# Reordering of the accumulator clear and the sort evacuation ahead of the first graph hop, with a rename and removal of unused declarations

A Trainium2 kernel in raw Bass, reviewed for correctness before it was run.

## The reference

~~~python
import numpy as np
import jax
import jax.numpy as jnp
def _softmax(x, axis=-1):
    return jax.nn.softmax(x, axis=axis)
def _gelu(x):
    return jax.nn.gelu(x, approximate=True)
def _silu(x):
    return jax.nn.silu(x)
def _sigmoid(x):
    return jax.nn.sigmoid(x)
def _layernorm(x, axis=-1, eps=1e-05):
    m = jnp.mean(x, axis=axis, keepdims=True)
    v = jnp.var(x, axis=axis, keepdims=True)
    return (x - m) / jnp.sqrt(v + eps)
def _scatter_add(tgt, idx, src, axis=0):
    return tgt.at[idx].add(src)
def _segment_sum(src, seg, n):
    return jax.ops.segment_sum(src, seg, n)
kernel_name = 'mk_gnn_ffn_d2_gnn_r32_ca5d2a'
def setup_inputs(seed: int=0):
    np.random.seed(seed)
    _w = jnp.asarray
    def _rec_inputs():
        import jax
        import jax.numpy as jnp
        _gk = jax.random.key(seed)
        x = -0.0002117 + 1 * jax.random.normal(jax.random.fold_in(_gk, 1), (3125, 256), jnp.float32)
        src = jax.random.randint(jax.random.fold_in(_gk, 2), (50000,), 0, 3125, jnp.int32)
        dst = jnp.minimum((3125 * jax.random.uniform(jax.random.fold_in(_gk, 3), (50000,)) ** 2.0).astype(jnp.int32), 99999)
        _o = jnp.argsort(dst, stable=True)
        src = src[_o]
        dst = dst[_o]
        edge_weight = jax.random.uniform(jax.random.fold_in(_gk, 13), (50000,), jnp.float32, 0.0, 1)
        return (x, src, dst, edge_weight)
    x, src, dst, edge_weight = _rec_inputs()
    def _L0_gnn_setup():
        import jax, jax.numpy as jnp
        import numpy as np
        N_NODES = 3125
        N_EDGES = 100000
        D_IN = 256
        D_OUT = 256
        key = jax.random.key(seed)
        k1, k2, k3, k4, k5 = jax.random.split(key, 5)
        x = jax.random.normal(k1, (N_NODES, D_IN), dtype=jnp.float32)
        limit = float(np.sqrt(6.0 / (D_IN + D_OUT)))
        weight = jax.random.uniform(k2, (D_IN, D_OUT), dtype=jnp.float32, minval=-limit, maxval=limit)
        edge_val = jax.random.uniform(k3, (N_EDGES,), dtype=jnp.float32)
        edge_row = jax.random.randint(k4, (N_EDGES,), 0, N_NODES, dtype=jnp.int32)
        edge_col = jax.random.randint(k5, (N_EDGES,), 0, N_NODES, dtype=jnp.int32)
        return {'x': x, 'weight': weight, 'edge_val': edge_val, 'edge_row': edge_row, 'edge_col': edge_col}
    _L0_gnn_all = _L0_gnn_setup()
    _L0_gnn_in = {k: v for k, v in _L0_gnn_all.items() if k in ('weight',)}
    del _L0_gnn_all
    def _L0_ffn_setup():
        import jax, jax.numpy as jnp
        import numpy as np
        N_EXPERTS = 8
        TOP_K = 2
        key = jax.random.key(seed)
        ks = jax.random.split(key, 5)
        B, T, C, E, H = (8, 64, 256, 8, 682)
        scale = 1.0 / np.sqrt(C)
        return {'x': jax.random.normal(ks[0], (B, T, C), dtype=jnp.float32), 'router_w': jax.random.normal(ks[1], (E, C), dtype=jnp.float32) * scale, 'w1': jax.random.normal(ks[2], (E, H, C), dtype=jnp.float32) * scale, 'w2': jax.random.normal(ks[3], (E, C, H), dtype=jnp.float32) * (1.0 / np.sqrt(H)), 'w3': jax.random.normal(ks[4], (E, H, C), dtype=jnp.float32) * scale}
    _L0_ffn_all = _L0_ffn_setup()
    _L0_ffn_in = {k: v for k, v in _L0_ffn_all.items() if k in ('router_w', 'w1', 'w2', 'w3')}
    del _L0_ffn_all
    def _L1_gnn_setup():
        import jax, jax.numpy as jnp
        import numpy as np
        N_NODES = 50000
        N_EDGES = 25000
        N_FEAT = 256
        N_CLASSES = 256
        K_HOPS = 2
        key = jax.random.key(seed)
        k1, k2, k3 = jax.random.split(key, 3)
        x = jax.random.normal(k1, (N_NODES, N_FEAT), dtype=jnp.float32)
        edge_index = jax.random.randint(k2, (2, N_EDGES), 0, N_NODES, dtype=jnp.int32)
        W = jax.random.normal(k3, (N_CLASSES, N_FEAT), dtype=jnp.float32) * 0.05
        b = jnp.zeros((N_CLASSES,), dtype=jnp.float32)
        return {'x': x, 'edge_index': edge_index, 'W': W, 'b': b}
    _L1_gnn_all = _L1_gnn_setup()
    _L1_gnn_in = {k: v for k, v in _L1_gnn_all.items() if k in ('W', 'b')}
    del _L1_gnn_all
    def _L1_ffn_setup():
        import jax, jax.numpy as jnp
        import numpy as np
        E = 8
        K = 2
        D = 256
        H = 512
        DOUT = 256
        EPS = 1e-05
        key = jax.random.key(seed)
        ks = jax.random.split(key, 9)
        s = 0.02
        return {'x': jax.random.normal(ks[0], (4, 256, D), jnp.float32), 'gamma': 1.0 + 0.05 * jax.random.normal(ks[1], (D,), jnp.float32), 'beta': 0.05 * jax.random.normal(ks[2], (D,), jnp.float32), 'Wr': 0.01 * jax.random.normal(ks[3], (D, E), jnp.float32), 'br': jnp.zeros((E,), jnp.float32), 'W1': s * jax.random.normal(ks[4], (E, D, H), jnp.float32), 'b1': s * jax.random.normal(ks[5], (E, H), jnp.float32), 'W2': s * jax.random.normal(ks[6], (E, H, DOUT), jnp.float32), 'b2': s * jax.random.normal(ks[7], (E, DOUT), jnp.float32)}
    _L1_ffn_all = _L1_ffn_setup()
    _L1_ffn_in = {k: v for k, v in _L1_ffn_all.items() if k in ('gamma', 'beta', 'Wr', 'br', 'W1', 'b1', 'W2', 'b2')}
    del _L1_ffn_all
    return {'x': x, 'src': src, 'dst': dst, 'edge_weight': edge_weight, 'L0_gnn_weight': _L0_gnn_in['weight'], 'L0_ffn_router_w': _L0_ffn_in['router_w'], 'L0_ffn_w1': _L0_ffn_in['w1'], 'L0_ffn_w2': _L0_ffn_in['w2'], 'L0_ffn_w3': _L0_ffn_in['w3'], 'L1_gnn_W': _L1_gnn_in['W'], 'L1_gnn_b': _L1_gnn_in['b'], 'L1_ffn_gamma': _L1_ffn_in['gamma'], 'L1_ffn_beta': _L1_ffn_in['beta'], 'L1_ffn_Wr': _L1_ffn_in['Wr'], 'L1_ffn_br': _L1_ffn_in['br'], 'L1_ffn_W1': _L1_ffn_in['W1'], 'L1_ffn_b1': _L1_ffn_in['b1'], 'L1_ffn_W2': _L1_ffn_in['W2'], 'L1_ffn_b2': _L1_ffn_in['b2']}
def reference(x, src, dst, edge_weight, L0_gnn_weight, L0_ffn_router_w, L0_ffn_w1, L0_ffn_w2, L0_ffn_w3, L1_gnn_W, L1_gnn_b, L1_ffn_gamma, L1_ffn_beta, L1_ffn_Wr, L1_ffn_br, L1_ffn_W1, L1_ffn_b1, L1_ffn_W2, L1_ffn_b2):
    import jax
    import jax.numpy as jnp
    def _L0_gnn_ref(x, weight, edge_val, edge_row, edge_col):
        import jax, jax.numpy as jnp
        import numpy as np
        N_NODES = 3125
        N_EDGES = 100000
        D_IN = 256
        D_OUT = 256
        support = x @ weight
        msgs = support[edge_col] * edge_val[:, None]
        out = jax.ops.segment_sum(msgs, edge_row, num_segments=N_NODES)
        return jax.nn.relu(out)
    def _L0_ffn_ref(x, router_w, w1, w2, w3):
        import jax, jax.numpy as jnp
        import numpy as np
        N_EXPERTS = 8
        TOP_K = 2
        B, T, C = x.shape
        flat = x.reshape(-1, C)
        logits = flat @ router_w.T
        probs = jax.nn.softmax(logits, axis=-1)
        topk_probs, topk_idx = jax.lax.top_k(probs, TOP_K)
        topk_probs = topk_probs / (jnp.sum(topk_probs, axis=-1, keepdims=True) + 1e-09)
        onehot = jax.nn.one_hot(topk_idx, N_EXPERTS, dtype=flat.dtype)
        gates = jnp.einsum('nk,nke->ne', topk_probs, onehot)
        h1 = jnp.einsum('nc,ehc->neh', flat, w1)
        h3 = jnp.einsum('nc,ehc->neh', flat, w3)
        h = jax.nn.silu(h1) * h3
        y = jnp.einsum('neh,ech->nec', h, w2)
        out = jnp.einsum('ne,nec->nc', gates, y)
        return out.reshape(B, T, C)
    def _L1_gnn_ref(x, edge_index, W, b):
        import jax, jax.numpy as jnp
        import numpy as np
        N_NODES = 50000
        N_EDGES = 25000
        N_FEAT = 256
        N_CLASSES = 256
        K_HOPS = 2
        n = x.shape[0]
        loop = jnp.arange(n, dtype=edge_index.dtype)
        row = jnp.concatenate([edge_index[0], loop])
        col = jnp.concatenate([edge_index[1], loop])
        deg = jax.ops.segment_sum(jnp.ones_like(col, dtype=x.dtype), col, num_segments=n)
        dinv = jnp.where(deg > 0, jax.lax.rsqrt(deg), jnp.zeros_like(deg))
        norm = dinv[row] * dinv[col]
        def hop(h, _):
            msg = h[row] * norm[:, None]
            h_new = jax.ops.segment_sum(msg, col, num_segments=n)
            return (h_new, None)
        h, _ = jax.lax.scan(hop, x, None, length=K_HOPS)
        logits = h @ W.T + b
        return jax.nn.log_softmax(logits, axis=1)
    def _L1_ffn_ref(x, gamma, beta, Wr, br, W1, b1, W2, b2):
        import jax, jax.numpy as jnp
        import numpy as np
        E = 8
        K = 2
        D = 256
        H = 512
        DOUT = 256
        EPS = 1e-05
        mu = jnp.mean(x, axis=-1, keepdims=True)
        var = jnp.mean(jnp.square(x - mu), axis=-1, keepdims=True)
        xn = (x - mu) * jax.lax.rsqrt(var + EPS) * gamma + beta
        logits = jnp.einsum('bsd,de->bse', xn, Wr) + br
        top_vals, top_idx = jax.lax.top_k(logits, K)
        w = jax.nn.softmax(top_vals, axis=-1)
        w_full = jnp.einsum('bsk,bske->bse', w, jax.nn.one_hot(top_idx, E, dtype=w.dtype))
        y = jnp.zeros(x.shape[:-1] + (DOUT,), x.dtype)
        for e in range(E):
            h = jax.nn.gelu(jnp.einsum('bsd,dh->bsh', xn, W1[e]) + b1[e], approximate=False)
            y_e = jnp.einsum('bsh,hd->bsd', h, W2[e]) + b2[e]
            y = y + y_e * w_full[..., e, None]
        return y
    edge_index = jnp.stack([src, dst])
    x = x + _L0_gnn_ref(_layernorm(x, axis=-1), L0_gnn_weight, edge_weight, src, dst)
    x = x + _L0_ffn_ref(_layernorm(x, axis=-1)[None], L0_ffn_router_w, L0_ffn_w1, L0_ffn_w2, L0_ffn_w3)[0]
    x = x + _L1_gnn_ref(_layernorm(x, axis=-1), edge_index, L1_gnn_W, L1_gnn_b)
    x = x + _L1_ffn_ref(_layernorm(x, axis=-1)[None], L1_ffn_gamma, L1_ffn_beta, L1_ffn_Wr, L1_ffn_br, L1_ffn_W1, L1_ffn_b1, L1_ffn_W2, L1_ffn_b2)[0]
    return x
_drawn_inputs = setup_inputs
def setup_inputs(seed=0):
    import zlib
    import numpy as np
    out = dict(_drawn_inputs(seed))
    spreads = {'L1_gnn_b': (0.0, 0.378), 'L1_ffn_br': (0.0, 0.8)}
    factors = {'L1_gnn_W': 2.725,
     'L1_ffn_gamma': 8.0,
     'L1_ffn_beta': 8.0,
     'L1_ffn_Wr': 6.012,
     'L1_ffn_W1': 5.227,
     'L1_ffn_b1': 38.25,
     'L1_ffn_W2': 5.057,
     'L1_ffn_b2': 63.539}
    for name, (base, spread) in spreads.items():
        noise = np.random.default_rng([zlib.crc32(name.encode()), seed]).standard_normal(out[name].shape)
        drawn = base * np.exp(spread * noise) if base else spread * noise
        out[name] = jnp.asarray(drawn.astype(out[name].dtype))
    for name, factor in factors.items():
        out[name] = (out[name] * factor).astype(out[name].dtype)
    return out
~~~

## The kernel before

This version passed the check below.

Parts that the change does not touch are left out, as marked.

~~~python
import concourse.bass as bass
from concourse import mybir
from contextlib import ExitStack
FP32 = mybir.dt.float32
FP16 = mybir.dt.float16
BF16 = mybir.dt.bfloat16
I32 = mybir.dt.int32
ALU = mybir.AluOpType
ACT = mybir.ActivationFunctionType
AX = mybir.AxisListType
P = 128
NODES, C = 3125, 256
EDGES = 50000
NT = 26
FULL = NODES // P
REST = NODES - FULL * P
ROWS = NT * P
NB = FULL + 1
EC = 392
ELAST = EDGES - (P - 1) * EC
PADKEY = NT * P
NCH = 416
RANK_AT = 6
GU = 16
HT = NCH // GU
CP = 176
SLOTS = P * NCH
MID = 1600
SU = 4
DU = 14
# ... lines 31 to 35 left out
TT = 56
TP = 4
FT = NT // TP
TR = NT - FT * TP
FIRST = 3
PRE = 4
GP = (EC // (TT // 2) - 2) // 2
EPS = 1e-5
BIG = 3.0e38
HALF = H0 // 2
CLAMPED = "table() limits the offsets to those of the last tile or expert before they are stored"
# ... lines 47 to 79 left out
def gnn_moe_program(nc, x_in, src, dst, edge_weight, w_gnn0, router0, w1_0, w2_0, w3_0,
                    w_gnn1, b_gnn1, gamma, beta, wr1, br1, w1_1, b1_1, w2_1, b2_1, out):
    ctx = ExitStack()
    with ctx:
        def sb(name, shape, dt=FP32):
            return ctx.enter_context(nc.sbuf_tensor(name, shape, dt))
        def sem(name):
            return ctx.enter_context(nc.semaphore(name))
        def dram(name, shape):
            return nc.dram_tensor(name, shape, FP32, kind="Internal").ap()
# ... lines 90 to 94 left out
        kept_t = dram("kept_t", (P, 4 * EC))
        y_t = [dram("y0_t", (TT * P, C)), dram("y1_t", (TT * P, C))]
        tables = [support_t, u1_t, u2_t]
        X = sb("X", [P, NT * C])
        A = sb("A", [P, NT * C])
        W = sb("W", [P, 34112])
        S = sb("S", [P, 6 * C])
        iota_f = sb("iota_f", [P, P])
        ident = sb("ident", [P, P])
        below = sb("below", [P, P])
        ones = sb("ones", [P, P])
        iota_h = sb("iota_h", [P, NCH], FP16)
        pcol = sb("pcol", [P, 1])
        low_s = [sb("low0", [P, NCH]), sb("low1", [P, NCH])]
        idx_s = [sb("idx0", [P, NCH], I32), sb("idx1", [P, NCH], I32)]
# ... lines 110 to 116 left out
        stats = S[:, 0:NT // 2 * 6].rearrange("p (t n) -> p t n", n=6)
        small = sb("small", [P, 192])
        istage = sb("istage", [P, 32], I32)
        pstage = sb("pstage", [P, 2, 14])
        x3 = X[:, :].rearrange("p (t c) -> p t c", c=C)
        a3 = A[:, :].rearrange("p (t c) -> p t c", c=C)
        ps = ctx.enter_context(nc.psum_tensor("ps", [P, 8, 512], FP32))
# ... lines 124 to 134 left out
        back0 = X[:, 0:3 * NCH].rearrange("p (t w) -> p t w", w=3)
        behind0 = X[0:NB, 6 * EC:6 * EC + NCH]
        K0 = GU * C + 4 * P
        kept = X[:, K0:K0 + 4 * EC]
# ... lines 139 to 141 left out
        ta1, tb1, pos1 = [S[:, k * EC:(k + 1) * EC] for k in range(3)]
        behind1 = S[0:NB, 0:NCH]
        oc = A[:, 0:SU * NCH // 2].bitcast(BF16).rearrange("p (s n) -> p s n", s=SU)
        LO = SU * NCH // 2
        Lh = A[:, LO:LO + SU * 2 * 64].bitcast(FP16).rearrange("p (s k n) -> p s k n", s=SU, k=2)
        LB = LO + SU * 2 * 64
# ... lines 148 to 150 left out
        ZW = NCH // 4
# ... lines 152 to 178 left out
        br_s = wslice(E8)
        rows1 = wslice(GU * C)
        oh1 = wslice(4 * P)
        rows0 = X[:, 0:GU * C]
        oh0 = X[:, GU * C:GU * C + 4 * P]
        hop_rows = [r.rearrange("p (g c) -> p g c", g=GU) for r in (rows0, rows1, rows1)]
        hop_oh = [r.rearrange("p (g c) -> p g c", g=4) for r in (oh0, oh1, oh1)]
        PA = 3072 + 2 * H0
        xn = [slots(A, PA), slots(A, 0), slots(rows1, 0), slots(A, 0)]
        xT = [slots(A, PA + TP * C), slots(A, TP * C), slots(rows1, TP * C), slots(A, TP * C)]
        inv_lane = [A[:, k * NB * 64:(k + 1) * NB * 64].bitcast(FP16).rearrange("p (t n) -> p t n", t=NB) for k in range(2)]
        INV = P
        inv_tile = [S[:, INV + k * NB * TT // 2:INV + (k + 1) * NB * TT // 2].bitcast(FP16).rearrange("p (t n) -> p t n", t=NB)
                    for k in range(2)]
        xs = A[:, 0:2 * C].rearrange("p (s c) -> p s c", s=2)
        fT = A[:, 512:512 + C]
        sil = A[:, 768:768 + H0]
        hh = A[:, 1450:1450 + H0]
        hT = A[:, 2132:2132 + H0C * P]
        ys = A[:, 2900:2900 + 2 * C].rearrange("p (s c) -> p s c", s=2)
        yg = A[:, 0:2 * TP * C].rearrange("p (s k c) -> p s k c", s=TP, k=2)
        keptA = A[:, 3412:3412 + 4 * EC]
        words1A = keptA[:, 0:2 * EC].rearrange("p (t w) -> p t w", w=2)
        place1A = keptA[:, 2 * EC:3 * EC].bitcast(I32)
        key1A = keptA[:, 3 * EC:4 * EC]
        back1 = A[:, 5000:5000 + 2 * NCH].rearrange("p (t w) -> p t w", w=2)
        R = 5100
        lg = A[:, R:R + NT * E8].rearrange("p (t e) -> p t e", e=E8)
        pr = A[:, R + 208:R + 416].rearrange("p (t e) -> p t e", e=E8)
        ta = A[:, R + 416:R + 624].rearrange("p (t e) -> p t e", e=E8)
        tb = A[:, R + 624:R + 832].rearrange("p (t e) -> p t e", e=E8)
        MS = A[:, R + 832:R + 832 + 2 * NT * E8].rearrange("p (e c) -> p e c", e=E8)
        v1 = A[:, R + 1248:R + 1248 + NT]
        v2 = A[:, R + 1274:R + 1274 + NT]
        v3 = A[:, R + 1300:R + 1300 + NT]
        fpos = A[:, R + 1326:R + 1326 + 2 * NT]
        ft1 = A[:, R + 1378:R + 1378 + 2 * NT]
        ft2 = A[:, R + 1430:R + 1430 + 2 * NT]
        run = A[:, TP * C:TP * C + 2 * NT * E8]
        wrev = A[:, R + 1482:R + 1490]
        v1b = A[:, R + 1490:R + 1490 + NT]
        gate = sb("gate", [P, 2, NT])
        gath_i = sb("gath_i", [P, 2, NT], I32)
        token_of = sb("token_of", [P, TT], I32)
        eoff = sb("eoff", [1, TT], I32)
        v_signal = small[0:1, 190:191]
        cnt = small[:, 0:26]
        incl = small[:, 32:58]
        padn = small[:, 64:90]
        init = small[:, 96:122]
        i1 = small[:, 128:154].bitcast(I32)
        i2 = small[:, 160:186].bitcast(I32)
        est = S[0:1, 0:TT]
        ecount = S[0:1, TT:2 * TT]
        const_ready = sem("const_ready")
        dve_step = sem("dve_step")
        act_step = sem("act_step")
        pool_step = sem("pool_step")
        x_half_loaded = [sem(f"x_half{h}_loaded") for h in range(2)]
        wg0_loaded = sem("wg0_loaded")
        edges_loaded = [sem("edges0_loaded"), sem("edges1_loaded")]
        sorted_zeroed = sem("sorted_zeroed")
        ranked = [sem("ranked0"), sem("ranked1")]
        placed = [[sem(f"placed{k}_{h}") for h in range(2)] for k in range(2)]
        placed_back = [sem("placed0_back"), sem("placed1_back")]
        kept_stored = sem("kept_stored")
        relu_added = sem("relu_added")
        xn_stored = [[sem(f"xn{m}_stored{h}") for h in range(2)] for m in range(2)]
        token_onehots = sem("token_onehots")
        token_mm = sem("token_mm")
        token_ready = sem("token_ready")
        kept_loaded = sem("kept_loaded")
        counted_onehot = sem("counted_onehot")
        edges_cleared = sem("edges_cleared")
        x_free = sem("x_free")
        raw_loaded = [sem(f"raw_w{k}_loaded") for k in (1, 3, 2)]
        raw_transposed = sem("raw_transposed")
        raw_copied = sem("raw_copied")
        gnn1_loaded = sem("gnn1_loaded")
        ffn1_loaded = sem("ffn1_loaded")
        small_mm_in = sem("small_mm_in")
        small_mm_out = sem("small_mm_out")
        x_reloaded = sem("x_reloaded")
        hops_added = [sem(f"hop{h}_added") for h in range(3)]
        hops_mm = [sem(f"hop{h}_mm") for h in range(3)]
        hops_oh = [sem(f"hop{h}_onehot") for h in range(3)]
        row_gathered = [sem(f"row_gathered{g}") for g in range(GU)]
        hop_table = [sem(f"hop{h}_table") for h in range(3)]
        hop_staged = [sem(f"hop{h}_staged") for h in range(3)]
        hop_start = [sem(f"hop{h}_start") for h in range(3)]
        sort_onehot = sem("sort_onehot")
        sort_onehot_plain = sem("sort_onehot_plain")
        sort_weighted = sem("sort_weighted")
        sort_mm = sem("sort_mm")
        sort_ready = [sem(f"sort{k}_ready") for k in range(2)]
        proj = [{n: sem(f"proj{k}_{n}") for n in ("xn", "tr", "xt", "mm", "ev")} for k in range(4)]
        support_out = [sem(f"support_out{s}") for s in range(2)]
        routed = sem("routed")
        wgT_ready = sem("wgT_ready")
        dve_to_act = sem("dve_to_act")
        act_to_dve = sem("act_to_dve")
        log_sum_ready = sem("log_sum_ready")
        ffn = [{n: sem(f"ffn{m}_{n}") for n in ("tx", "fT", "h", "act", "hh", "th", "hT", "y", "ys", "bias")} for m in range(2)]
        xs_loaded = [[sem(f"xs{m}_loaded{s}") for s in range(2)] for m in range(2)]
        ys_stored = [[sem(f"ys{m}_stored{s}") for s in range(2)] for m in range(2)]
        y_gathered = [[sem(f"y{m}_gathered{s}") for s in range(TP)] for m in range(2)]
        comb_used = [sem(f"comb{m}_used") for m in range(2)]
        out_done = sem("out_done")
        block = ctx.enter_context(nc.Block())
        NI = NT // 2
        def tile(ap3, t):
            if isinstance(t, int):
                return ap3[:, t, :]
            return ap3[:, bass.ds(t, 1), :].rearrange("p a c -> p (a c)")
        def col(ap2, t):
# ... lines 294 to 296 left out
        ON_DVE, ON_PE = (mybir.EngineType.DVE,), (mybir.EngineType.PE,)
# ... lines 298 to 306 left out
        def _(sp):
# ... lines 308 to 317 left out
            for k in range(2):
                w = 3 - k
                sp.dma_start(sorted_t[k][0:SLOTS, :].rearrange("(p n) w -> p (n w)", p=P).rearrange("p (n m) -> p n m", m=ZW),
                             zero.rearrange("p (a m) -> p a m", a=1).to_broadcast([P, 4 * w, ZW])
                             ).then_inc(sorted_zeroed, 16)
            def store_tiles(table, from_slots, ready, done):
                rows = table.rearrange("(t p) c -> p t c", p=P)
# ... lines 325 to 349 left out
            def mixture(m):
                yr = y_t[m].rearrange("(t p) c -> t p c", p=P)
                def store(q, s):
# ... lines 353 to 355 left out
                    sp.dma_start(row, ys[:, s, :]).then_inc(ys_stored[m][s], 16)
                with sp.Fori(0, TT // 2) as i:
                    for s in range(2):
                        store(2 * i + s, s)
# ... lines 360 to 363 left out
            sp.dma_start(back1, sorted_t[1][0:SLOTS, :].rearrange("(p n) w -> p n w", p=P)).then_inc(placed_back[1], 16)
            sp.wait_ge(ffn[0]["y"], TT)
            sp.dma_start(wgn, w_gnn1.rearrange("(m p) c -> p m c", p=P)).then_inc(gnn1_loaded, 16)
            sp.dma_start(bg, b_gnn1.rearrange("(a n) -> a n", a=1).to_broadcast([P, C])).then_inc(gnn1_loaded, 16)
# ... lines 368 to 372 left out
            for h in (1, 2):
                for half in range(2):
                    sp.wait_ge(hop_start[h], half + 1)
                    sp.dma_start(tables[h].rearrange("(t p) c -> p t c", p=P)[:, half * NI:(half + 1) * NI, :],
                                 a3[:, half * NI:(half + 1) * NI, :]).then_inc(hop_table[h], 16)
# ... lines 378 to 395 left out
            sp.wait_ge(out_done, 16 * (FT + 1))
            sp.wait_ge(sorted_zeroed, 32)
            for s in range(2):
                sp.wait_ge(support_out[s], stores_of(s))
                for m in range(2):
                    sp.wait_ge(ys_stored[m][s], 16 * TT // 2)
                    sp.wait_ge(xn_stored[m][s], stores_of(s))
            for h in (1, 2):
                sp.wait_ge(hop_table[h], 32)
        @block.gpsimd
        def _(pool):
            pool.iota(iota_f[:, :], [[1, P]], base=0, channel_multiplier=0, allow_small_or_imprecise_dtypes=True).then_inc(pool_step, 1)
            pool.iota(iota_h[:, :], [[1, NCH]], base=0, channel_multiplier=0, allow_small_or_imprecise_dtypes=True).then_inc(pool_step, 1)
            pool.iota(pcol[:, :], [[0, 1]], base=0, channel_multiplier=1, allow_small_or_imprecise_dtypes=True).then_inc(pool_step, 1)
            pch = Chain(pool, pool_step)
            pch.n = 3
# ... lines 412 to 444 left out
            def mixture_rows(m):
# ... lines 446 to 448 left out
                def turn(i):
# ... lines 450 to 453 left out
                    for s in range(2):
# ... lines 455 to 460 left out
                        if m == 0:
                            place_group(1, place1A, words1A, i * 2 * GP + (PRE * 2 * (GP + 1) + GP * s), s, GP,
                                        i * (16 * GP) + 16 * PRE * (GP + 1))
                pch.loop(TT // 2, 5 if m == 0 else 1, turn)
            def mixture_gather(m):
                for s in range(2):
                    pool.wait_ge(ys_stored[m][s], 16 * TT // 2)
                def turn(i, halves=2):
                    for h in range(halves):
# ... lines 470 to 483 left out
            load_edges(pool, w_f, edge_weight, edges_loaded[0])
            pool.wait_ge(sorted_zeroed, 32)
            pool.wait_ge(ranked[0], 1)
            place(0, t2_i, words0, CP // 8, 4)
# ... lines 488 to 503 left out
        def _(pe):
# ... lines 505 to 532 left out
            def buckets_behind(k, below_t):
                pe.wait_ge(small_mm_in, k)
                nc.tensor.matmul(ps[0:33, 7, 64:64 + NCH], ones[0:NB, 0:33], below_t, start=True, stop=True).then_inc(small_mm_out, 1)
            def invert(m):
                for k in range(2):
                    pe.wait_ge(token_onehots, 2 * m + k + 1)
                    for t in range(NB):
                        last = nc.tensor.matmul(ps[:, 6, 0:TT], inv_lane[k][:, t, :], inv_tile[k][:, t, :],
                                                start=(k == 0 and t == 0), stop=(k == 1 and t == NB - 1), skip_group_check=True)
                    last.then_inc(token_mm, 1)
            def prep(e):
# ... lines 544 to 563 left out
            for e in range(FIRST):
                prep(e)
                if e == 0:
                    prefix(1, NB)
                    buckets_behind(2, behind0)
            pe.wait_ge(wg0_loaded, 32)
# ... lines 570 to 589 left out
            def hop(h):
# ... lines 591 to 599 left out
                if h == 0:
                    turns(pe, RANK_AT, turn)
                    prefix(3, NB)
                    turn(RANK_AT)
                    buckets_behind(4, behind1)
# ... lines 605 to 608 left out
            def mixture(m):
# ... lines 610 to 665 left out
                turn_x(0, 0, 0)
                turns(pe, TT // 2 - 1, turn)
                turn(TT // 2 - 1, last=True)
                turn_h(TT - 1)
                down(TT - 1, expert(TT - 1))
            pe.wait_ge(raw_copied, 12 * E8)
            turns(pe, (EC - CP) // SU, sort_columns)
# ... lines 673 to 695 left out
        def _(act):
            AF = nc.scalar.activation
# ... lines 698 to 800 left out
            def mixture(m):
# ... lines 802 to 835 left out
                transposed_x(0)
                turns(act, TT // 2 - 1, turn)
                turn(TT // 2 - 1, last=True)
                transposed_h(TT - 1)
            stage_indices(0)
            root(2)
# ... lines 842 to 864 left out
        def _(dve):
            V = nc.vector
            ch = Chain(dve, dve_step)
            loop = ch.loop
            MID_TURN = -(-NI // TP)
# ... lines 870 to 888 left out
            V.memset(oth_i, 0).then_inc(edges_cleared, 1)
            ch(V.memset(small[:, :], 0.0), wait=False)
            V.memset(x0[:, FULL:NT, :], 0.0).then_inc(const_ready, 1)
            ch(V.memset(zero, 0.0))
            V.memset(ones[:, :], 1.0).then_inc(const_ready, 1)
            dve.wait_ge(pool_step, 3)
            V.tensor_scalar(ident[:, :], iota_f[:, :], pcol[:, :], None, ALU.is_equal).then_inc(const_ready, 1)
            V.tensor_scalar(below[:, :], iota_f[:, :], pcol[:, :], None, ALU.is_gt).then_inc(const_ready, 1)
            def padded_ends(n, bits):
                ch(V.tensor_scalar(i1[:, 0:n], ps[:, 7, 32:32 + n], float((1 << bits) - 1), None, ALU.add))
                ch(V.tensor_scalar(i2[:, 0:n], i1[:, 0:n], bits, bits, ALU.arith_shift_right, ALU.logical_shift_left))
                ch(V.tensor_copy(padn[:, 0:n], i2[:, 0:n]))
# ... lines 901 to 903 left out
            def running_pair(b):
                pair = [(n, t) for n, t in ((b, (t1_f, t2_f)), (b + 1, (earr(13), earr(14)))) if n < NB]
                lag = len(pair) - 1
                for n, (t, _) in pair:
                    ch(V.tensor_scalar(t, key_f, float(n), None, ALU.is_equal), wait=False)
                for n, (t, u) in pair:
                    ch.sync(lag)
# ... lines 911 to 918 left out
            def offsets_begin(below_t):
                ch(V.tensor_tensor(padn[0:NB, 0:NB], incl[0:NB, 0:NB], ident[0:NB, 0:NB], ALU.mult))
                ch(V.tensor_reduce(small[0:NB, 188:189], padn[0:NB, 0:NB], AX.X, ALU.add))
                V.tensor_scalar(below_t, iota_h[0:NB, 0:NCH], float(P), small[0:NB, 188:189], ALU.mult, ALU.is_ge).then_inc(small_mm_in, 1)
            def table(starts, count, n, width, ends):
                ch(V.memset(count, 0.0))
                for b in range(n):
                    ch(V.scalar_tensor_tensor(count, starts, incl[0:1, b:b + 1], count, ALU.is_ge, ALU.add))
                ch(V.tensor_scalar(count, count, float(ends), float(width), ALU.min, ALU.mult))
            def split_key(key, low_out, tile_out, low_i, tile_i):
                ch(V.tensor_scalar(tile_i, key, 7, None, ALU.arith_shift_right), wait=False)
# ... lines 930 to 937 left out
            def offsets(k, row):
                ch(V.memset(goff[k][:, 0:2], 0), wait=False)
                ch(V.tensor_scalar(goff[k][:, 2:NCH + 2], ps[row:row + 1, 7, 64:64 + NCH], float(NB - 1), float(C), ALU.min, ALU.mult))
            dve.wait_ge(edges_loaded[0], 96)
            split_key(key_i, low_f, key_f, t2_i, t1_i)
            ch(V.tensor_scalar(oth_f, oth_i, -float(MID), None, ALU.add), wait=False)
            for b in range(NB):
                ch(V.tensor_scalar((t1_f, t2_f, pos_f, lane_f)[b % 4], key_f, float(b), None, ALU.is_equal, ALU.add,
                                   accum_out=cnt[:, b:b + 1]), wait=(b % 4 == 3))
            ch.sync()
# ... lines 948 to 952 left out
                if n < 2:
                    ch(V.tensor_tensor(t1_f, w_f if n == 0 else t1_f, part, ALU.subtract))
            for n, part in enumerate((low_f, oth_f, w_f)):
                ch(V.tensor_copy(words0[:, :, n], part[:, 0:CP]), wait=False)
            dve.wait_ge(small_mm_out, 1)
            padded_ends(NB, 7)
            offsets_begin(behind0)
            dve.wait_ge(small_mm_out, 2)
            offsets(0, 0)
            for half in range(2):
                dve.wait_ge(x_half_loaded[half], 16 + 16 * half)
                half_stats(half, x0)
            inverse_root(1)
            def give(i, tiles=TP):
                for s in range(tiles):
                    q = TP * i + s
                    after(dve, proj[0]["tr"], q - (TP - 1))
                    normalise(q, xn[0][:, s, :], rstd, x0).then_inc(proj[0]["xn"], 1)
            for n in range(NB // 2 + 1):
                if n <= FT:
                    give(n, TP if n < FT else TR)
                running_pair(2 * n)
            ch(V.tensor_scalar(t1_i, pos_f, -1.0, None, ALU.add))
            ch(V.tensor_scalar(t2_i, t1_i, P - 1, None, ALU.bitwise_and), wait=False)
            ch(V.tensor_scalar(t1_i, t1_i, 7, None, ALU.arith_shift_right))
            ch(V.tensor_copy(lane_f, t2_i), wait=False)
            ch(V.tensor_copy(chunk_f, t1_i))
            V.scalar_tensor_tensor(t2_i, lane_f, float(NCH), chunk_f, ALU.mult, ALU.add).then_inc(ranked[0], 1)
            dve.wait_ge(raw_transposed, 11 * E8)
            def sort_columns(i):
                for s in range(SU):
                    q = SU * i + s
                    c = q + CP
                    after(dve, sort_mm, q - SU + 1)
                    V.tensor_scalar(Lb[:, s, 0, :], iota_h[:, 0:P], col(lane_f, c), None, ALU.is_equal).then_inc(sort_onehot_plain, 1)
                    V.tensor_scalar(oc[:, s, :], iota_h[:, :], col(chunk_f, c), None, ALU.is_equal)
                    V.tensor_scalar(Lh[:, s, 0, :], iota_h[:, 0:P], col(lane_f, c), col(low_f, c), ALU.is_equal, ALU.mult)
                    V.tensor_scalar(Lh[:, s, 1, :], iota_h[:, 0:P], col(lane_f, c), col(oth_f, c), ALU.is_equal, ALU.mult).then_inc(sort_onehot, 1)
            turns(dve, (EC - CP) // SU, sort_columns)
            dve.wait_ge(sort_mm, EC - CP)
            dve.wait_ge(sorted_zeroed, 32)
            V.memset(A[:, :], 0.0).then_inc(hop_start[0], 1)
            dve.wait_ge(placed_back[0], 16)
            ch(V.scalar_tensor_tensor(low_s[0][:, :], back0[:, :, 0], -1.0, ps[:, 0, 0:NCH], ALU.add, ALU.add), wait=False)
            ch(V.scalar_tensor_tensor(idx_s[0][:, :], back0[:, :, 1], float(MID), ps[:, 1, 0:NCH], ALU.add, ALU.add), wait=False)
            ch(V.tensor_tensor(wgt_s[:, :], back0[:, :, 2], ps[:, 4, 0:NCH], ALU.add))
            ch(V.tensor_tensor(wgt_s[:, :], wgt_s[:, :], ps[:, 3, 0:NCH], ALU.add))
            V.tensor_tensor(wgt_s[:, :], wgt_s[:, :], ps[:, 2, 0:NCH], ALU.add).then_inc(sort_ready[0], 1)
            dve.wait_ge(sort_ready[0], 1)
            dve.wait_ge(hop_start[0], 1)
            def hop(h):
                e = 0 if h == 0 else 1
                oh = hop_oh[h]
                def onehot(q, g):
                    after(dve, hops_mm[h], q - 3)
                    if h == 0:
                        ins = V.tensor_scalar(oh[:, g % 4, :], iota_f[:, :], col(low_s[e], q), col(wgt_s, q), ALU.is_equal, ALU.mult)
                    else:
                        ins = V.tensor_scalar(oh[:, g % 4, :], iota_f[:, :], col(low_s[e], q), None, ALU.is_equal)
                    ins.then_inc(hops_oh[h], 1)
                def add(q, g, at):
                    dve.wait_ge(hops_mm[h], q + 1)
                    after(dve, hops_added[h], q)
                    a = A[:, bass.ds(at, C)]
                    V.tensor_tensor(a, a, ps[:, g % 4, 0:C], ALU.add).then_inc(hops_added[h], 1)
                def offsets_of(n):
                    return in_registers(ON_DVE, goff[e], n, 8, (NB - 1) * C)
                def turn(i, beside=()):
                    for g in range(GU):
                        q = GU * i + g
                        if g % 8 == 0:
                            offs = offsets_of(q)
                        onehot(q, g)
                        if not (isinstance(i, int) and i == 0 and g < 2):
                            add(q - 2, (g - 2) % GU, offs[g % 8])
                        if g in beside:
                            beside[g](i)
                if h == 0:
                    turn(0, {1: second_clear, 9: second_words})
                    loop(RANK_AT, 5, lambda i: turn(i, {3 * n: second_count(n) for n in range(5)}), lo=1)
                    turn(RANK_AT, {0: second_counted, 8: second_ends})
                    loop(RANK_AT + 14, 8, lambda i: turn(i, {2: second_rank(0), 10: second_rank(1)}), lo=RANK_AT + 1)
                    turn(RANK_AT + 14, {2: second_places, 6: second_offsets})
                    with dve.Fori(RANK_AT + 15, HT) as i:
                        turn(i)
                else:
                    turns(dve, HT, turn)
                offs = in_registers(ON_DVE, goff[e], NCH, 2, (NB - 1) * C)
                for q in (NCH - 2, NCH - 1):
                    add(q, q % GU, offs[q % 2])
# ... lines 1043 to 1050 left out
            def second_count(n):
                def count(i):
                    b = 5 * i - 5 + n
                    ch(V.tensor_scalar(tb1, key1, iota_f[:, bass.ds(b, 1)], None, ALU.is_equal, ALU.add,
                                       accum_out=cnt[:, bass.ds(b, 1)]))
                return count
            def second_counted(i):
                V.memset(pos1, 0.0).then_inc(small_mm_in, 1)
            def second_ends(i):
                dve.wait_ge(small_mm_out, 4)
                padded_ends(NB, 7)
                offsets_begin(behind1)
            def second_rank(n):
                def rank(i):
                    dve.wait_ge(small_mm_out, 5)
                    b = 2 * i - 2 * (RANK_AT + 1) + n
                    running(b, key1, iota_f[:, bass.ds(b, 1)], init[:, bass.ds(b, 1)], ta1, tb1, pos1)
                return rank
            def second_places(i):
# ... lines 1070 to 1072 left out
                ch(V.tensor_scalar(a_i, a_i, 7, None, ALU.arith_shift_right))
                ch(V.scalar_tensor_tensor(pos1, b_i, float(NCH), a_i, ALU.mult, ALU.add))
                ch(V.tensor_scalar(ta1, iota_h[:, 0:EC], float(SLOTS - (P - 1) * NCH + 1), None, ALU.add))
                ch(V.scalar_tensor_tensor(tb1, key1, float(NT), ta1, ALU.is_equal, ALU.mult))
                V.tensor_tensor(place1, pos1, tb1, ALU.add).then_inc(ranked[1], 1)
            def second_offsets(i):
# ... lines 1079 to 1111 left out
                take(TP * FT, TR)
                dve.wait_ge(proj[k]["ev"], NT)
            def bc(v):
                return v.rearrange("p (t a) -> p t a", a=1).to_broadcast([P, NT, E8])
            def masks(val, drop):
                ch(V.tensor_copy(wrev, iota_f[:, 0:E8]))
                ch(V.tensor_scalar(wrev, wrev, -1.0, float(E8), ALU.mult, ALU.add))
                wb = wrev.rearrange("p (a e) -> p a e", a=1).to_broadcast([P, NT, E8])
                for k in range(2):
                    ch(V.tensor_reduce(v1 if k == 0 else v2, val, AX.X, ALU.max))
                    ch(V.tensor_tensor(ta, val, bc(v1 if k == 0 else v2), ALU.is_equal))
                    ch(V.tensor_tensor(ta, ta, wb, ALU.mult))
                    ch(V.tensor_reduce(v3, ta, AX.X, ALU.max))
                    Mk = MS[:, :, k * NT:(k + 1) * NT].rearrange("p e t -> p t e")
                    ch(V.tensor_tensor(Mk, ta, bc(v3), ALU.is_equal))
                    if k == 0:
                        ch(V.tensor_scalar(ta, Mk, -drop, None, ALU.mult))
                        ch(V.tensor_tensor(val, val, ta, ALU.add))
                for k in range(2):
                    mk = MS[:, :, k * NT + FULL]
                    ch(V.tensor_scalar(v3[:, 0:1], pcol[:, :], float(REST), None, ALU.is_lt))
                    ch(V.tensor_scalar(mk, mk, v3[:, 0:1], None, ALU.mult))
                    ch(V.memset(MS[:, :, k * NT + NT - 1], 0.0))
            def places(m):
                V.tensor_reduce(cnt[:, 0:E8], MS, AX.X, ALU.add).then_inc(small_mm_in, 1)
                dve.wait_ge(small_mm_out, 6 + 2 * m)
                padded_ends(E8, 7)
                ms = MS.rearrange("p e c -> p (e c)")
                ch(V.tensor_tensor_scan(run, ms, ms, 0.0, ALU.add, ALU.max))
                run3 = run.rearrange("p (e c) -> p e c", e=E8)
                ch(V.tensor_tensor(init[:, 1:E8], init[:, 1:E8], run3[:, 0:E8 - 1, 2 * NT - 1], ALU.subtract))
                ch(V.tensor_tensor(run3, run3, init[:, 0:E8].rearrange("p (e a) -> p e a", a=1).to_broadcast([P, E8, 2 * NT]), ALU.add))
                ch(V.tensor_tensor(run3, run3, MS, ALU.mult))
                ch(V.tensor_reduce(fpos, run3.rearrange("p e c -> p c e"), AX.X, ALU.add))
                ch(V.tensor_scalar(gath_i[:, :, :].rearrange("p k t -> p (k t)"), fpos, -1.0, 0.0, ALU.add, ALU.max), wait=False)
                ch(V.tensor_scalar(ft1.bitcast(I32), fpos, -1.0, None, ALU.add))
                ch(V.tensor_scalar(ft2.bitcast(I32), ft1.bitcast(I32), P - 1, None, ALU.bitwise_and))
                ch(V.tensor_copy(fpos, ft2.bitcast(I32)))
                ch(V.tensor_scalar(ft2.bitcast(I32), ft1.bitcast(I32), 7, None, ALU.arith_shift_right))
                ch(V.tensor_copy(ft1, ft2.bitcast(I32)))
                ch(V.tensor_scalar(v1b, iota_f[:, 0:NT], float(P), pcol[:, :], ALU.mult, ALU.add))
                ch(V.tensor_scalar(v1b, v1b, -float(MID), None, ALU.add))
                for h in range(2):
                    dve.wait_ge(xn_stored[m][h], stores_of(h))
                for k in range(2):
                    def spread(cols, n):
                        return cols.rearrange("p (t a) -> p t a", a=1).to_broadcast([P, NB, n])
                    lanes, tiles = fpos[:, k * NT:k * NT + NB], ft1[:, k * NT:k * NT + NB]
                    ch(V.tensor_tensor(inv_tile[k], iota_h[:, 0:TT].rearrange("p (a n) -> p a n", a=1).to_broadcast([P, NB, TT]),
                                       spread(tiles, TT), ALU.is_equal), wait=False)
                    ch(V.tensor_tensor(inv_lane[k], iota_h[:, 0:P].rearrange("p (a n) -> p a n", a=1).to_broadcast([P, NB, P]),
                                       spread(lanes, P), ALU.is_equal))
                    V.tensor_tensor(inv_tile[k], inv_tile[k], spread(v1b[:, 0:NB], TT), ALU.mult).then_inc(token_onehots, 1)
                ch(V.tensor_scalar(est, iota_f[0:1, 0:TT], float(P), None, ALU.mult))
                table(est, ecount, E8, 1, E8 - 1)
                V.tensor_copy(eoff[:, :], ecount).then_inc(routed, 1)
                dve.wait_ge(routed, m + 1)
                dve.wait_ge(token_mm, 2 * m + 2)
                V.tensor_scalar(token_of[:, :], ps[:, 6, 0:TT], float(MID), None, ALU.add).then_inc(token_ready, 1)
            def combine(m):
                def turn(i, tiles=TP):
                    for s in range(tiles):
                        t = TP * i + s
                        dve.wait_ge(y_gathered[m][s], i * 32 + 32)
                        ch(V.scalar_tensor_tensor(tile(x3, t), yg[:, s, 0, :], col(gate[:, 0, :], t), tile(x3, t), ALU.mult, ALU.add))
                        V.scalar_tensor_tensor(tile(x3, t), yg[:, s, 1, :], col(gate[:, 1, :], t), tile(x3, t), ALU.mult, ALU.add).then_inc(comb_used[m], 1)
                if m == 0:
                    loop(MID_TURN, TP, turn)
                    dve.wait_ge(comb_used[m], MID_TURN * TP)
                    half_stats(0)
                    loop(FT, TP, turn, lo=MID_TURN)
                    dve.wait_ge(comb_used[m], FT * TP)
                    tile_stats(NI, FT * TP)
                else:
                    loop(FT, TP, turn)
                turn(FT, TR)
                dve.wait_ge(comb_used[m], NT)
            inverse_root(2)
            route_project(1)
            ch(V.tensor_reduce(v1, lg, AX.X, ALU.max))
            V.tensor_tensor(tb, lg, bc(v1), ALU.subtract).then_inc(dve_to_act, 1)
            dve.wait_ge(act_to_dve, 3)
            ch(V.tensor_reduce(v1, ta, AX.X, ALU.add))
            ch(V.reciprocal(v1, v1))
            ch(V.tensor_tensor(pr, ta, bc(v1), ALU.mult))
            masks(pr, 2.0)
            ch(V.tensor_tensor(v3, v1, v2, ALU.add))
            ch(V.tensor_scalar(v3, v3, 1e-9, None, ALU.add))
            ch(V.reciprocal(v3, v3))
            ch(V.tensor_tensor(gate[:, 0, :], v1, v3, ALU.mult))
            ch(V.tensor_tensor(gate[:, 1, :], v2, v3, ALU.mult))
            places(0)
            def mixture(m):
# ... lines 1205 to 1230 left out
                def turn(i):
# ... lines 1232 to 1237 left out
                    for s in range(2):
# ... lines 1239 to 1242 left out
                        elif not (isinstance(i, int) and i == 0):
                            result(q - 1, 1, i - 1)
                turns(dve, TT // 2, turn, peel=2)
                result(TT - 1, 1, TT // 2 - 1)
            ch(V.memset(dinv2[:, :], 1.0))
            dve.wait_ge(kept_loaded, 16)
# ... lines 1249 to 1257 left out
            for t in range(NT):
                ins = normalise(t, tile(a3, t), cnt)
                if t % NI == NI - 1:
                    ins.then_inc(hop_start[1], 1)
            dve.wait_ge(hop_start[1], 2)
            hop(1)
            for half in range(2):
                part = a3[:, half * NI:(half + 1) * NI, :]
                by = dinv2[:, half * NI:(half + 1) * NI].rearrange("p (t a) -> p t a", a=1).to_broadcast([P, NI, C])
                V.tensor_tensor(part, part, by, ALU.mult).then_inc(hop_start[2], 1)
            dve.wait_ge(hop_start[2], 2)
            hop(2)
            def logits(i, tiles=TP):
# ... lines 1271 to 1308 left out
_INS = ['x', 'src', 'dst', 'edge_weight', 'L0_gnn_weight', 'L0_ffn_router_w', 'L0_ffn_w1', 'L0_ffn_w2', 'L0_ffn_w3',
        'L1_gnn_W', 'L1_gnn_b', 'L1_ffn_gamma', 'L1_ffn_beta', 'L1_ffn_Wr', 'L1_ffn_br',
        'L1_ffn_W1', 'L1_ffn_b1', 'L1_ffn_W2', 'L1_ffn_b2']
_OUT = ((3125, 256), 'float32')
def kernel(**inputs):
# ... lines 1314 to 1319 left out
    for name in _INS:
        a = _np.ascontiguousarray(inputs[name])
        arrays[f"in_{name}_dram"] = a
        args[name] = nc.dram_tensor(f"in_{name}_dram", a.shape, _mybir.dt.from_np(a.dtype), kind="ExternalInput").ap()
    out = nc.dram_tensor("out_dram", _OUT[0], _mybir.dt.from_np(_np.dtype(_OUT[1])), kind="ExternalOutput").ap()
# ... lines 1325 to 1332 left out
~~~

## The change

The accumulator `A` must be zero before the first hop adds into it, but the gathers of that hop need the sorted indices, not the cleared `A`. The change evacuates the sort results first and raises `sort_ready[0]`. It then clears `A` and raises `hop_start[0]`, so staging and gathering can start while the Vector engine clears. It also renames `v1b` to `token` and drops the view `v_signal` and the semaphore `x_free`, which are no longer needed.

~~~diff
--- before.py
+++ after.py
@@ -215,14 +215,13 @@
         ft1 = A[:, R + 1378:R + 1378 + 2 * NT]
         ft2 = A[:, R + 1430:R + 1430 + 2 * NT]
         run = A[:, TP * C:TP * C + 2 * NT * E8]
         wrev = A[:, R + 1482:R + 1490]
-        v1b = A[:, R + 1490:R + 1490 + NT]
+        token = A[:, R + 1490:R + 1490 + NT]
         gate = sb("gate", [P, 2, NT])
         gath_i = sb("gath_i", [P, 2, NT], I32)
         token_of = sb("token_of", [P, TT], I32)
         eoff = sb("eoff", [1, TT], I32)
-        v_signal = small[0:1, 190:191]
         cnt = small[:, 0:26]
         incl = small[:, 32:58]
         padn = small[:, 64:90]
         init = small[:, 96:122]
@@ -249,9 +248,8 @@
         token_ready = sem("token_ready")
         kept_loaded = sem("kept_loaded")
         counted_onehot = sem("counted_onehot")
         edges_cleared = sem("edges_cleared")
-        x_free = sem("x_free")
         raw_loaded = [sem(f"raw_w{k}_loaded") for k in (1, 3, 2)]
         raw_transposed = sem("raw_transposed")
         raw_copied = sem("raw_copied")
         gnn1_loaded = sem("gnn1_loaded")
@@ -989,17 +987,17 @@
                     V.tensor_scalar(Lh[:, s, 0, :], iota_h[:, 0:P], col(lane_f, c), col(low_f, c), ALU.is_equal, ALU.mult)
                     V.tensor_scalar(Lh[:, s, 1, :], iota_h[:, 0:P], col(lane_f, c), col(oth_f, c), ALU.is_equal, ALU.mult).then_inc(sort_onehot, 1)
             turns(dve, (EC - CP) // SU, sort_columns)
             dve.wait_ge(sort_mm, EC - CP)
-            dve.wait_ge(sorted_zeroed, 32)
-            V.memset(A[:, :], 0.0).then_inc(hop_start[0], 1)
             dve.wait_ge(placed_back[0], 16)
             ch(V.scalar_tensor_tensor(low_s[0][:, :], back0[:, :, 0], -1.0, ps[:, 0, 0:NCH], ALU.add, ALU.add), wait=False)
             ch(V.scalar_tensor_tensor(idx_s[0][:, :], back0[:, :, 1], float(MID), ps[:, 1, 0:NCH], ALU.add, ALU.add), wait=False)
             ch(V.tensor_tensor(wgt_s[:, :], back0[:, :, 2], ps[:, 4, 0:NCH], ALU.add))
             ch(V.tensor_tensor(wgt_s[:, :], wgt_s[:, :], ps[:, 3, 0:NCH], ALU.add))
             V.tensor_tensor(wgt_s[:, :], wgt_s[:, :], ps[:, 2, 0:NCH], ALU.add).then_inc(sort_ready[0], 1)
             dve.wait_ge(sort_ready[0], 1)
+            dve.wait_ge(sorted_zeroed, 32)
+            V.memset(A[:, :], 0.0).then_inc(hop_start[0], 1)
             dve.wait_ge(hop_start[0], 1)
             def hop(h):
                 e = 0 if h == 0 else 1
                 oh = hop_oh[h]
@@ -1148,10 +1146,10 @@
                 ch(V.tensor_scalar(ft2.bitcast(I32), ft1.bitcast(I32), P - 1, None, ALU.bitwise_and))
                 ch(V.tensor_copy(fpos, ft2.bitcast(I32)))
                 ch(V.tensor_scalar(ft2.bitcast(I32), ft1.bitcast(I32), 7, None, ALU.arith_shift_right))
                 ch(V.tensor_copy(ft1, ft2.bitcast(I32)))
-                ch(V.tensor_scalar(v1b, iota_f[:, 0:NT], float(P), pcol[:, :], ALU.mult, ALU.add))
-                ch(V.tensor_scalar(v1b, v1b, -float(MID), None, ALU.add))
+                ch(V.tensor_scalar(token, iota_f[:, 0:NT], float(P), pcol[:, :], ALU.mult, ALU.add))
+                ch(V.tensor_scalar(token, token, -float(MID), None, ALU.add))
                 for h in range(2):
                     dve.wait_ge(xn_stored[m][h], stores_of(h))
                 for k in range(2):
                     def spread(cols, n):
@@ -1160,9 +1158,9 @@
                     ch(V.tensor_tensor(inv_tile[k], iota_h[:, 0:TT].rearrange("p (a n) -> p a n", a=1).to_broadcast([P, NB, TT]),
                                        spread(tiles, TT), ALU.is_equal), wait=False)
                     ch(V.tensor_tensor(inv_lane[k], iota_h[:, 0:P].rearrange("p (a n) -> p a n", a=1).to_broadcast([P, NB, P]),
                                        spread(lanes, P), ALU.is_equal))
-                    V.tensor_tensor(inv_tile[k], inv_tile[k], spread(v1b[:, 0:NB], TT), ALU.mult).then_inc(token_onehots, 1)
+                    V.tensor_tensor(inv_tile[k], inv_tile[k], spread(token[:, 0:NB], TT), ALU.mult).then_inc(token_onehots, 1)
                 ch(V.tensor_scalar(est, iota_f[0:1, 0:TT], float(P), None, ALU.mult))
                 table(est, ecount, E8, 1, E8 - 1)
                 V.tensor_copy(eoff[:, :], ecount).then_inc(routed, 1)
                 dve.wait_ge(routed, m + 1)
~~~

## The check

The check is the build for the chip, then a run in the instruction-level simulator with its race detector on. The run must end, and the outputs must be finite and agree with the reference within bounds. The ways it can end:

A. it passes
B. a data race: two accesses to the same memory (SBUF, PSUM or DRAM) that nothing orders, a PSUM bank conflict among them
C. a semaphore race: a wait that different increments can meet, or an increment or clear that is not ordered with a wait and can change what the wait sees
D. deadlock or hang: instructions wait on each other for ever, whether the build finds the cycle, the simulator stops, or the run times out
E. NaN or inf turns up in an output or on the way
F. wrong values: finite, but they differ from the reference by more than the check allows
G. a read of memory that was never written or still holds another tile's data, or an access out of bounds
H. the build refuses the kernel: no space, an operand or instruction that the hardware rules do not allow, or a check of the builder such as low-precision accumulation
I. the chip stops the program with an error

## The review, before the run

The only change in execution is the place of `V.memset(A[:, :], 0.0).then_inc(hop_start[0], 1)` and its `sorted_zeroed` wait. They now follow the three waits and five evacuations that lead to `sort_ready[0]`.

**Accesses to `A` before the clear.** The sort's `oc` and `Lh` lie in `A`, and PE reads them. `dve.wait_ge(sort_mm, EC - CP)` waits for all 392 - 176 = 216 column products and still precedes the memset. The zero source of the two `sorted_t` fills is covered by `dve.wait_ge(sorted_zeroed, 32)`, two DMAs of 16, which moved together with the memset. The raw weights in `A` were drained earlier by `raw_transposed` at `11 * E8` and, on PE, by `raw_copied` at `12 * E8`. The memset now also follows `placed_back[0]`, so it is ordered after at least as much as before.

**Does the later clear destroy a result?** The evacuations write `low_s[0]`, `idx_s[0]` and `wgt_s`. The first two are their own `sb` tensors. The allocation of `wgt_s` is not shown, but hop 0 reads it in every `onehot` while it adds into columns of `A` across all node tiles. It therefore could not lie in `A` in the version that passed. The same holds for `goff[0]`. `back0` is `X[:, 0:1248]`, which is outside `A`.

**Accesses to `A` after the clear.** `dve.wait_ge(hop_start[0], 1)` stays directly before `hop`, so the first `add` cannot overtake the memset. The count is one increment against a wait for 1. Later readers of `A` come after `hops_added[0]`, which follows the adds.

**Consumers of `sort_ready[0]`.** They may now run beside the memset. Index staging uses `idx_s` and `istage`, and gathers write `rows0` in `X[:, 0:4096]`. Neither touches `A`. `rows0` overlaps `back0`, but the evacuations that read `back0` finish before `sort_ready[0]`. The first two are issued with `wait=False`, the chained `wgt_s` operations after them wait, and the final add carries the increment. This part is unchanged.

**PSUM.** Evacuation reads banks 0 to 4, and hop products write `ps[:, g % 4, 0:C]`. A hop product needs a one-hot, and one-hots are issued after both DVE waits. The memset touches no PSUM, so no new bank pairing arises.

**Deadlock.** This deserves the least trust. DVE now waits on `placed_back[0]` before it raises `hop_start[0]`. If the hidden SP code held the `back0` load on `hop_start[0]`, the two would wait for ever. That load needs the scatter (`placed[0]`) and dead columns at `X[:, 0:1248]`. `hop_start[0]` marks the clear of `A`, not the release of `X`, so it would be an odd gate. The sort reads its edge columns only from `CP` on, so the first columns of an array may already be dead. The shown SP waits use `hop_start[1]` and `hop_start[2]` only. The scatter itself needs `sorted_zeroed` and `ranked[0]`, both raised earlier. No visible line closes the cycle.

**`sort_ready[0]` itself.** DVE waits on its own increment of 1, issued just before. This is fine.

**Names.** All three visible uses of `v1b` in `places` and its definition became `token`, with the same slice `R + 1490` of width `NT`. `v_signal` and `x_free` have no visible use. A use in the hidden parts would stop the build with a name error, but every edited line is in the diff and such a slip is unlikely. One semaphore fewer cannot cause a shortage.

**Numerics, shapes, uninitialised reads.** The operands and arithmetic are identical, and `A` is fully written with zeros before the first read-modify-write.

Chances: A 0.83, B 0.04, C 0.01, D 0.06, E 0.01, F 0.02, G 0.01, H 0.02, I 0.00.

Forecast: A

## The result

The version passed the check.

## Which parts matter

Each of these was run through the same check:

- the change without its part at lines 993 to 994 (from `dve.wait_ge(sorted_zeroed, 32)`) of the kernel before: passed the check
- the change without its part at lines 1002 to 1002 (from `dve.wait_ge(hop_start[0], 1)`) of the kernel before: deadlocked ("DeadlockException: Deadlock detected! / simulate(): machine quiescent with 9 timeline(s) still parked — deadlock: /   core 0 I-103: parked on SemWait { wait: SyncWait { sync_type: semaphore, id: 129, ant_name: Some("edges_cleared"), wait_mode: sem_ge_imm, wait_value: Some(2), wait_reg: None }, receive_overhead_ns: 0 }")

## Why

The change moves one clear and the wait in front of it. The version passed, so no ordering that the move gave up was needed in the run.

**Before the clear.** The sort's operands `oc` and `Lh` are views of `A`, and PE reads them. `dve.wait_ge(sort_mm, EC - CP)` waits for 392 - 176 = 216 products and still stands above the new place. A clear moved above it could overwrite operands in use. That slip was not run.

**The wait that moved along.** `dve.wait_ge(sorted_zeroed, 32)` covers the two fills, 16 each. The scatter side also has `pool.wait_ge(sorted_zeroed, 32)` before `place(0, t2_i, words0, CP // 8, 4)`. If the load behind `placed_back[0]` follows the scatter, as its name says, the moved wait is met on arrival. That load is in a left-out part.

**The evacuations now run before the clear.** Their destinations must lie outside `A`. `low_s` and `idx_s` are tensors of their own. The source `back0` is `X[:, 0:3 * NCH]`, columns 0 to 1247 of `X`. The allocation of `wgt_s` is left out, but hop 0 reads it through `col(wgt_s, q)` while adding into `A`, in a version that passed. An evacuation target inside `A` would now be zeroed. That slip was not run.

**Work released by `sort_ready[0]`.** It can now overlap the clear. The gathered rows go to `rows0`, which is `X[:, 0:GU * C]`, so they stay off `A`. They do cover `back0`, whose last read is not later than the add that raises `sort_ready[0]`. The race detector reported nothing.

**After the clear.** On DVE the order is the memset with `then_inc(hop_start[0], 1)`, then `dve.wait_ge(hop_start[0], 1)`, then `hop` with its read-modify-write on `A[:, bass.ds(at, C)]`. One increment meets a wait for 1.

**The run without the insertion at line 1002.** Both copies of the clear are gone, so nothing visible raises `hop_start[0]`. DVE reaches `dve.wait_ge(hop_start[0], 1)` before hop 0, and the memset that should stand just above it is absent. Hop 0's first turn names `second_clear`, which is never reached. The message prints a wait for `edges_cleared` at 2. The visible increment, after `V.memset(oth_i, 0)`, gives 1. The second probably comes from `second_clear`, whose body is left out. On that reading the printed waiter is downstream of DVE, and the missing increment is the cause. Of the 9 parked timelines only this one is printed.

**The run that kept lines 993 to 994.** `A` is cleared twice and `hop_start[0]` reaches 2. It passed. The early clear is therefore harmless but unneeded, since the full change passes without it. In that run the first clear already meets the wait for 1, so the line no longer waits for the second clear, yet no race was reported. The run thus does not show that this wait is what protects the first add. The `hops_mm[h]` wait in `add` may give an order too.

**Not settled.** No timing is shown, so the gain from the overlap is unknown. The rename and the removed names were not run apart from the rest of the change.

## On a chip

A pass does not show that gathers really overlap the clear on a chip. The Trainium skill's SBUF page says VectorE and GpSimd share a port pair under an exclusive lock, and that GpSimd-issued DMAs can starve for descriptors while VectorE runs a 2-port instruction; it lists copy, cast and `tensor_scalar` there, not `memset`. The Trainium skill's page "VectorE: DVE Perf Modes" gives a `memset` one cycle per element on trn2, which points away from a 2-port mode for this clear. The engine of the left-out gathers and any chip run are not shown.

## The review in hindsight

The forecast was right. The deciding step was to place the moved memset between two fixed lines, after `dve.wait_ge(sort_mm, EC - CP)` and before `dve.wait_ge(hop_start[0], 1)`, and then to check that each evacuation source and target lies outside `A`. The argument for `wgt_s` held without its allocation, because hop 0 reads it while adding into `A`. It needs one more step: the add offsets are bounded by `(NB - 1) * C`, so the adds stop below column 6400 of 6656, and the 256 columns left cannot hold 416 weights of float32, the default of `sb`.

Giving deadlock the largest share after passing was reasonable. DVE does now wait on `placed_back[0]` before raising `hop_start[0]`, and the pass shows that no left-out wait closes that cycle.

A minor flaw remains. "The zero source of the two `sorted_t` fills is covered" treats `zero` as a part of `A`, and the sentence on the raw weights does the same for them. Their definitions are left out, so both were inferences stated as fact. The wait order made them plausible, and the forecast did not depend on them.

## What to carry to other kernels

When a clear moves later, check four sides: the last readers of the old contents still finish before it, nothing that the crossed stretch reads or writes lies in the cleared buffer, no wait that the clear now follows depends on its signal, and what orders the later accesses still stands after it, such as the wait on its semaphore at a count that no other increment can meet. The run with neither copy of the clear shows the cost of losing its increment: a deadlock whose printed waiter names a different semaphore. When work moves behind an earlier signal, list what that signal releases and check that those buffers are disjoint from the one being cleared.
